# Sharing the query normalisation between the Vector engine and GpSimd, with the value-copy order on the Scalar engine rearranged

A Trainium2 kernel in raw Bass, reviewed for correctness before it was run.

## The reference

~~~python
import numpy as np
import jax
import jax.numpy as jnp
def _softmax(x, axis=-1):
    return jax.nn.softmax(x, axis=axis)
def _gelu(x):
    return jax.nn.gelu(x, approximate=True)
def _silu(x):
    return jax.nn.silu(x)
def _sigmoid(x):
    return jax.nn.sigmoid(x)
def _layernorm(x, axis=-1, eps=1e-05):
    m = jnp.mean(x, axis=axis, keepdims=True)
    v = jnp.var(x, axis=axis, keepdims=True)
    return (x - m) / jnp.sqrt(v + eps)
def _scatter_add(tgt, idx, src, axis=0):
    return tgt.at[idx].add(src)
def _segment_sum(src, seg, n):
    return jax.ops.segment_sum(src, seg, n)
kernel_name = 'mk_audio_tower_d1_tok_audfeat768_r4_106b0e'
def setup_inputs(seed: int=0):
    np.random.seed(seed)
    _w = jnp.asarray
    def _rec_inputs():
        import jax
        import jax.numpy as jnp
        _rk = jax.random.key(seed)
        x = 0.000106427 + 1.00001 * jax.random.normal(jax.random.fold_in(_rk, 1), (16, 750, 192), jnp.float32)
        return x
    x = _rec_inputs()
    def _L0_tok_setup():
        import jax, jax.numpy as jnp
        import numpy as np
        D_MODEL = 192
        SEGMENT_SIZE = 128
        DILATION_RATE = 2
        key = jax.random.key(seed)
        x = jax.random.normal(key, (4, 4096, D_MODEL), dtype=jnp.float32)
        return {'x': x}
    _L0_tok_all = _L0_tok_setup()
    _L0_tok_in = {k: v for k, v in _L0_tok_all.items() if k in ()}
    del _L0_tok_all
    def _L0_attn_setup():
        import jax, jax.numpy as jnp
        import numpy as np
        import math
        DIM = 192
        HEADS = 12
        HEAD_DIM = DIM // HEADS
        key = jax.random.key(seed)
        ks = jax.random.split(key, 9)
        s = 1.0 / math.sqrt(DIM)
        x = jax.random.normal(ks[0], (8, 1024, DIM), dtype=jnp.float32)
        Wq = jax.random.normal(ks[1], (DIM, DIM), dtype=jnp.float32) * s
        bq = jnp.zeros((DIM,), dtype=jnp.float32)
        Wk = jax.random.normal(ks[2], (DIM, DIM), dtype=jnp.float32) * s
        bk = jnp.zeros((DIM,), dtype=jnp.float32)
        Wv = jax.random.normal(ks[3], (DIM, DIM), dtype=jnp.float32) * s
        bv = jnp.zeros((DIM,), dtype=jnp.float32)
        Wp = jax.random.normal(ks[4], (DIM, DIM), dtype=jnp.float32) * s
        bp = jnp.zeros((DIM,), dtype=jnp.float32)
        return {'x': x, 'Wq': Wq, 'bq': bq, 'Wk': Wk, 'bk': bk, 'Wv': Wv, 'bv': bv, 'Wp': Wp, 'bp': bp}
    _L0_attn_all = _L0_attn_setup()
    _L0_attn_in = {k: v for k, v in _L0_attn_all.items() if k in ('Wq', 'bq', 'Wk', 'bk', 'Wv', 'bv', 'Wp', 'bp')}
    del _L0_attn_all
    def _L0_ffn_setup():
        import jax, jax.numpy as jnp
        import numpy as np
        DEPTH = 11
        def _fff_forward(inputs, weights_in, weights_out, depth=DEPTH):
            B, S, _ = inputs.shape
            n_nodes = weights_in.shape[0]
            max_index = n_nodes - 1
            all_logits = jnp.einsum('bsd,nd->bsn', inputs, weights_in)
            def step(prev_idx, _):
                sel = jnp.clip(prev_idx, 0, max_index)
                logits = jnp.take_along_axis(all_logits, sel[..., None], axis=-1)[..., 0]
                new_idx = jnp.clip(2 * sel + 1 + (logits > 0).astype(sel.dtype), 0, max_index)
                return (new_idx, (logits, new_idx))
            idx0 = jnp.zeros((B, S), dtype=jnp.int32)
            _, (logits_seq, idx_seq) = jax.lax.scan(step, idx0, None, length=depth - 1)
            logits = jnp.concatenate([jnp.zeros((1, B, S), all_logits.dtype), logits_seq], axis=0)
            node_idx = jnp.concatenate([idx0[None], idx_seq], axis=0)
            act = jax.nn.gelu(logits, approximate=False)
            onehot = jax.nn.one_hot(node_idx, n_nodes, dtype=act.dtype)
            coeff = jnp.einsum('dbs,dbsn->bsn', act, onehot)
            return jnp.einsum('bsn,nd->bsd', coeff, weights_out)
        key = jax.random.key(seed)
        k1, k2, k3 = jax.random.split(key, 3)
        B, S, D = (4, 1024, 192)
        n_nodes = 2 * DEPTH - 1
        return {'inputs': jax.random.normal(k1, (B, S, D), dtype=jnp.float32), 'weights_in': jax.random.normal(k2, (n_nodes, D), dtype=jnp.float32), 'weights_out': jax.random.normal(k3, (n_nodes, D), dtype=jnp.float32)}
    _L0_ffn_all = _L0_ffn_setup()
    _L0_ffn_in = {k: v for k, v in _L0_ffn_all.items() if k in ('weights_in', 'weights_out')}
    del _L0_ffn_all
    return {'x': x, 'L0_attn_Wq': _L0_attn_in['Wq'], 'L0_attn_bq': _L0_attn_in['bq'], 'L0_attn_Wk': _L0_attn_in['Wk'], 'L0_attn_bk': _L0_attn_in['bk'], 'L0_attn_Wv': _L0_attn_in['Wv'], 'L0_attn_bv': _L0_attn_in['bv'], 'L0_attn_Wp': _L0_attn_in['Wp'], 'L0_attn_bp': _L0_attn_in['bp'], 'L0_ffn_weights_in': _L0_ffn_in['weights_in'], 'L0_ffn_weights_out': _L0_ffn_in['weights_out']}
def reference(x, L0_attn_Wq, L0_attn_bq, L0_attn_Wk, L0_attn_bk, L0_attn_Wv, L0_attn_bv, L0_attn_Wp, L0_attn_bp, L0_ffn_weights_in, L0_ffn_weights_out):
    import jax
    import jax.numpy as jnp
    def _L0_tok_ref(x):
        import jax, jax.numpy as jnp
        import numpy as np
        D_MODEL = 192
        SEGMENT_SIZE = 128
        DILATION_RATE = 2
        B, S, D = x.shape
        pad = -S % SEGMENT_SIZE
        if pad:
            x = jnp.pad(x, ((0, 0), (0, pad), (0, 0)))
        xs = x.reshape(B, -1, SEGMENT_SIZE, D)[:, :, ::DILATION_RATE, :]
        scale = 1.0 / jnp.sqrt(jnp.asarray(D, dtype=x.dtype))
        scores = jnp.einsum('bnqd,bnkd->bnqk', xs, xs) * scale
        attn = jax.nn.softmax(scores, axis=-1)
        out = jnp.einsum('bnqk,bnkd->bnqd', attn, xs)
        return out.reshape(B, -1, D)
    def _L0_attn_ref(x, Wq, bq, Wk, bk, Wv, bv, Wp, bp):
        import jax, jax.numpy as jnp
        import numpy as np
        import math
        DIM = 192
        HEADS = 12
        HEAD_DIM = DIM // HEADS
        B, N, C = x.shape
        H, D = (HEADS, HEAD_DIM)
        q = (x @ Wq.T + bq).reshape(B, N, H, D).transpose(0, 2, 1, 3)
        k = (x @ Wk.T + bk).reshape(B, N, H, D).transpose(0, 2, 1, 3)
        v = (x @ Wv.T + bv).reshape(B, N, H, D).transpose(0, 2, 1, 3)
        q = jax.nn.softmax(q, axis=-1)
        k = jax.nn.softmax(k, axis=-2)
        kv = jnp.einsum('bhnd,bhne->bhde', k, v) / math.sqrt(D)
        out = jnp.einsum('bhnd,bhde->bhne', q, kv)
        out = out.transpose(0, 2, 1, 3).reshape(B, N, C)
        return out @ Wp.T + bp
    def _L0_ffn_ref(inputs, weights_in, weights_out):
        import jax, jax.numpy as jnp
        import numpy as np
        DEPTH = 11
        def _fff_forward(inputs, weights_in, weights_out, depth=DEPTH):
            B, S, _ = inputs.shape
            n_nodes = weights_in.shape[0]
            max_index = n_nodes - 1
            all_logits = jnp.einsum('bsd,nd->bsn', inputs, weights_in)
            def step(prev_idx, _):
                sel = jnp.clip(prev_idx, 0, max_index)
                logits = jnp.take_along_axis(all_logits, sel[..., None], axis=-1)[..., 0]
                new_idx = jnp.clip(2 * sel + 1 + (logits > 0).astype(sel.dtype), 0, max_index)
                return (new_idx, (logits, new_idx))
            idx0 = jnp.zeros((B, S), dtype=jnp.int32)
            _, (logits_seq, idx_seq) = jax.lax.scan(step, idx0, None, length=depth - 1)
            logits = jnp.concatenate([jnp.zeros((1, B, S), all_logits.dtype), logits_seq], axis=0)
            node_idx = jnp.concatenate([idx0[None], idx_seq], axis=0)
            act = jax.nn.gelu(logits, approximate=False)
            onehot = jax.nn.one_hot(node_idx, n_nodes, dtype=act.dtype)
            coeff = jnp.einsum('dbs,dbsn->bsn', act, onehot)
            return jnp.einsum('bsn,nd->bsd', coeff, weights_out)
        return _fff_forward(inputs, weights_in, weights_out)
    h = _L0_tok_ref(x)
    h = h + _L0_attn_ref(_layernorm(h, axis=-1), L0_attn_Wq, L0_attn_bq, L0_attn_Wk, L0_attn_bk, L0_attn_Wv, L0_attn_bv, L0_attn_Wp, L0_attn_bp)
    h = h + _L0_ffn_ref(_layernorm(h, axis=-1), L0_ffn_weights_in, L0_ffn_weights_out)
    return h
_drawn_inputs = setup_inputs
def setup_inputs(seed=0):
    import zlib
    import numpy as np
    out = dict(_drawn_inputs(seed))
    spreads = {'L0_attn_bq': (0.0, 1.837),
     'L0_attn_bk': (0.0, 2.0),
     'L0_attn_bv': (0.0, 0.1),
     'L0_attn_bp': (0.0, 0.1)}
    factors = {}
    for name, (base, spread) in spreads.items():
        noise = np.random.default_rng([zlib.crc32(name.encode()), seed]).standard_normal(out[name].shape)
        drawn = base * np.exp(spread * noise) if base else spread * noise
        out[name] = jnp.asarray(drawn.astype(out[name].dtype))
    for name, factor in factors.items():
        out[name] = (out[name] * factor).astype(out[name].dtype)
    return out
~~~

## The kernel before

This version passed the check below.

Parts that the change does not touch are left out, as marked.

~~~python
import concourse.bass as bass
from concourse import mybir
from contextlib import ExitStack
def audio_tower_kernel(nc, x, Wq, bq, Wk, bk, Wv, bv, Wp, bp, W_in, W_out, out):
    F32, F32R = mybir.dt.float32, mybir.dt.float32r
    ALU = mybir.AluOpType
    ACT = mybir.ActivationFunctionType
    AX = mybir.AxisListType
    NBATCH, ROWS, D = x.shape
    SEGMENT, DILATION = 128, 2
    SEGTOK = SEGMENT // DILATION
    NTOK = -(-ROWS // SEGMENT) * SEGTOK
    P = 128
    NT = NTOK // P
    LAST = (ROWS - (NT - 1) * P * DILATION + DILATION - 1) // DILATION
    HD = 16
    HEADS = D // HD
    CH = D // 2
    GH = CH // HD
    NODES = W_in.shape[0]
    XD = D + NODES
    LEAVES = 32
    PAIRS = NBATCH // 2
    BANK = 512
    PAD = 256
    SCALE = float(D) ** -0.5
    EPS = 1e-5
    TREE_STEPS = 11
    A0 = 128
    B0 = D - A0
    CONSTANTS = 11
    STEPS_AT_END = 5.0
    ctx = ExitStack()
    with ctx:
        def sb(name, shape, dt=F32):
            return ctx.enter_context(nc.sbuf_tensor(name, shape, dt))
        def sem(name):
            return ctx.enter_context(nc.semaphore(name))
# ... lines 39 to 109 left out
        psum = ctx.enter_context(nc.psum_tensor("psum", [P, 8 * BANK], F32))
        def bank(b, n=1):
            return psum[:, b * BANK:(b + n) * BANK]
        def tiles_in(b, width):
            return bank(b, 2).rearrange("p (t c) -> p t c", c=PAD)[:, 0:NT, 0:width]
        yt_ps = [bank(b) for b in (5, 0)]
        x_ch_ps = [bank(6 + c) for c in range(2)]
        k_ps = [bank(3 + c) for c in range(2)]
        qv_ps = bank(5, 3).rearrange("p (t c) -> p t c", c=BANK)
        SW = P + NODES
        s_ps = bank(0)[:, 0:NT * SW].rearrange("p (t c) -> p t c", c=SW)
        coef_ps = [bank(b) for b in (6, 7)]
        k_tok_ps = bank(3, 2).rearrange("p (g x) -> p g x", x=BANK)[:, :, 0:NT * CH].rearrange("p g (t c) -> p t g c", c=CH)
        seg_pt_ps = bank(0)[0:SEGTOK, 0:NT * P].rearrange("p (t c) -> p t c", c=P)
        kv_ps = bank(5)[0:CH, 0:2 * CH].rearrange("p (g c) -> p g c", c=CH)
# ... lines 125 to 136 left out
        w_in_loaded, w_loaded, wp_loaded = sem("w_in_loaded"), sem("w_loaded"), sem("wp_loaded")
        biases_loaded, w_out_loaded = sem("biases_loaded"), sem("w_out_loaded")
        w_transposed, wp_transposed, router_transposed = sem("w_transposed"), sem("wp_transposed"), sem("router_transposed")
        w_in_centred, router_ready, w_high_done = sem("w_in_centred"), sem("router_ready"), sem("w_high_done")
        wp_router_done, setup_dve = sem("wp_router_done"), sem("setup_dve")
        wp_ready, m_const_done, const_ready = sem("wp_ready"), sem("m_const_done"), sem("const_ready")
        x_loaded = [sem("x_loaded0"), sem("x_loaded1")]
        x_ch_done, x_ch_copied = sem("x_ch_done"), sem("x_ch_copied")
        s_done, s_max_done, x_router_copied, s_shifted = sem("s_done"), sem("s_max_done"), sem("x_router_copied"), sem("s_shifted")
        seg_exp_done, seg_pt_done, seg_pt_copied = sem("seg_exp_done"), sem("seg_pt_done"), sem("seg_pt_copied")
        h_done, seg_rz_done, h_copied = sem("h_done"), sem("seg_rz_done"), sem("h_copied")
        stats1_done, moments1_done, var1_done, rstd1_done = sem("stats1_done"), sem("moments1_done"), sem("var1_done"), sem("rstd1_done")
        y_done, y_twice_done = sem("y_done"), sem("y_twice_done")
        yt_done, yt_high_done = sem("yt_done"), sem("yt_high_done")
        yt_low_done = sem("yt_low_done")
        k_done, k_max_done, k_neg_done, k_shift_done = sem("k_done"), sem("k_max_done"), sem("k_neg_done"), sem("k_shift_done")
        k_exp_done, k_tok_done, k_tok_copied, k_rsum_done = sem("k_exp_done"), sem("k_tok_done"), sem("k_tok_copied"), sem("k_rsum_done")
        qv_done, v_copied = sem("qv_done"), sem("v_copied")
        q_max_done, q_shifted, q_exp_done, q_sum_done, q_rsum_done, q_norm_done = (
            sem("q_max_done"), sem("q_shifted"), sem("q_exp_done"), sem("q_sum_done"), sem("q_rsum_done"), sem("q_norm_done"))
        q_ch_done, q_ch_copied = sem("q_ch_done"), sem("q_ch_copied")
        kv_done, kv_masked, mix_done, mix_ready = sem("kv_done"), sem("kv_masked"), sem("mix_done"), sem("mix_ready")
        out_done, h2_done = sem("out_done"), sem("h2_done")
        stats2_done, moments2_done, var2_done, rstd2_done, logits_done = (
            sem("stats2_done"), sem("moments2_done"), sem("var2_done"), sem("rstd2_done"), sem("logits_done"))
        gelu_done, coef_high_done, coef_done = sem("gelu_done"), sem("coef_high_done"), sem("coef_done")
        tree_step = sem("tree_step")
        coef_t_done, coef_t_copied, ffn_done, result_done = sem("coef_t_done"), sem("coef_t_copied"), sem("ffn_done"), sem("result_done")
        wait_passed = sem("wait_passed")
        tokens_kept = sem("tokens_kept")
        stored = sem("stored")
        def wait(eng, semaphore, count):
            if not (isinstance(count, int) and count <= 0):
                eng.wait_ge(semaphore, count)
        def wait_first(eng, semaphore, count):
            eng.wait_ge(semaphore, count)
            eng.nop().then_inc(wait_passed, 1)
        def schedule(eng, slot, looped=PAIRS - 1):
# ... lines 175 to 190 left out
        def stages(b, pair):
            tree = pair if b is None or b[1] == 0 else None
            products = pair if b is None or b[1] == 1 else None
            return tree, products
        def number(batch):
            return 2 * batch[0] + batch[1]
        def ended_before(b, pair):
            if b is None:
                return None if pair is None else (PAIRS - 1, 1)
            if b[1] == 1:
                return b[0], 0
            return None if isinstance(b[0], int) and b[0] == 0 else (b[0] - 1, 1)
        def seg_half(s):
            return slice(s * SEGTOK, (s + 1) * SEGTOK)
        def is_ahead(batch):
            return batch[1] == 1
        def next_ahead(m):
            return None if m is None or m[1] == 1 else (m[0], 1)
        coef4 = coef_split[:, :, :].bitcast(F32R).rearrange("p t (s e l) -> p t s e l", e=2, l=LEAVES)
        coef4_f = coef_split[:, :, :].rearrange("p t (s e l) -> p t s e l", e=2, l=LEAVES)
        coef_twice = coef[:, :, :].unsqueeze(2).to_broadcast([P, 2 * NT, 2, LEAVES])
        block = ctx.enter_context(nc.Block())
        @block.sync
        def _(sp):
            def load_x(batch):
                j, p = batch
                rows = x[bass.ds(number(batch), 1), :, :].rearrange("a r c -> (a r) c")
                whole = rows[0:(NT - 1) * P * DILATION, :].rearrange("(t q s) c -> q t s c", q=P, s=DILATION)
                sp.dma_start(x_tok[p][:, 0:NT - 1, 0:D], whole[:, :, 0, :]).then_inc(x_loaded[p], 16)
                rest = rows[(NT - 1) * P * DILATION:ROWS, :].rearrange("(q s) c -> q s c", s=DILATION)
                sp.dma_start(x_tok[p][0:LAST, NT - 1, 0:D], rest[:, 0, :]).then_inc(x_loaded[p], 16)
            sp.dma_start(w_in[:, :], W_in).then_inc(w_in_loaded, 16)
            sp.wait_ge(tiles_cleared, 2)
            load_x((0, 0))
            sp.dma_start(wp_nat[:, :, :], Wp.rearrange("(h o) i -> o h i", h=2)).then_inc(wp_loaded, 16)
            for col, b in ((bp_col, bp), (bv_col, bv), (bk_col, bk)):
                sp.dma_start(col[:, :], b.rearrange("(g c) -> c g", g=2),
# ... lines 228 to 234 left out
            for s in range(4):
                at = s * LEAVES
                sp.dma_start(w_out_raw[at:at + NODES - 1, :], W_out[1:NODES, :]).then_inc(w_out_loaded, 16)
                sp.dma_start(w_out_raw[at + NODES - 1:at + NODES - 1 + NODES - first, :],
                             W_out[NODES - 1:NODES, :].to_broadcast([NODES - first, D])).then_inc(w_out_loaded, 16)
            def store(pair):
                sp.wait_ge(result_done, 2 * (pair + 1))
                dst = out[bass.ds(2 * pair, 2), :, :].rearrange("a (t q) c -> q (a t) c", q=P)
                sp.dma_start(dst, result[:, :, :]).then_inc(stored, 16)
            def slot(b, n, m, pair):
                if n is not None and not (isinstance(n[0], int) and n[0] + 1 >= PAIRS):
                    sp.wait_ge(h_done, number(n) + 1)
                    load_x((n[0] + 1, n[1]))
                if stages(b, pair)[1] is not None:
# ... lines 249 to 252 left out
        def _(pool):
            for i in range(2):
                nc.gpsimd.memset(x_tok[i][:, NT - 1, 0:D], 0.0).then_inc(tiles_cleared, 1)
            nc.gpsimd.memset(ident[:, :], 0.0).then_inc(const_built, 1)
            nc.gpsimd.memset(head_mask[:, :], float(HD) ** -0.5).then_inc(const_built, 1)
            pool.wait_ge(const_built, 2)
            nc.gpsimd.affine_select(out=ident[:, :], in_=ident[:, :], compare_op=ALU.not_equal, fill=1.0,
# ... lines 260 to 263 left out
            nc.gpsimd.affine_select(out=heads, in_=heads, compare_op=ALU.is_ge, fill=0.0, base=0,
                                    pattern=[[-HD, GH], [0, HD]], channel_multiplier=1).then_inc(const_built, 1)
            pool.wait_ge(const_built, 3)
            nc.gpsimd.affine_select(out=heads, in_=heads, compare_op=ALU.is_ge, fill=0.0, base=HD - 1,
                                    pattern=[[HD, GH], [0, HD]], channel_multiplier=-1).then_inc(const_built, 1)
            nc.gpsimd.memset(seg_pt[:, :, :], 0.0).then_inc(const_built, 1)
            for i in range(2):
# ... lines 271 to 276 left out
            HALF = NODES // 2
# ... lines 278 to 284 left out
            def tree_paths(pair):
# ... lines 286 to 288 left out
                for k, (lo, hi) in enumerate(((3, 7), (7, 15), (15, NODES))):
                    kids = reach[:, :, lo:hi].rearrange("p t (n c) -> p t n c", c=2)
                    step(pair, 2 + k, nc.gpsimd.tensor_tensor(kids, kids, twice(reach[:, :, (lo - 1) // 2:(hi - 1) // 2]), ALU.mult))
                step(pair, 5, nc.gpsimd.tensor_tensor(tail1[:, :], reach[:, :, HALF], reach[:, :, 5], ALU.add))
                step(pair, 6, nc.gpsimd.tensor_tensor(tail2[:, :], tail1[:, :], reach[:, :, 6], ALU.add))
            def tree_coefficients(pair):
                pool.wait_ge(gelu_done, pair + 1)
                wait(pool, coef_done, pair)
                head = coef[:, :, 0:NODES - 1].rearrange("p t (n c) -> p t n c", c=2)
                step(pair, 7, nc.gpsimd.tensor_tensor(head, child, twice(gelu[:, :, 0:HALF]), ALU.mult))
                step(pair, 8, nc.gpsimd.tensor_tensor(reach[:, :, NODES - 1], reach[:, :, NODES - 1], tail2[:, :], ALU.add))
                step(pair, 9, nc.gpsimd.tensor_tensor(coef[:, :, NODES - 1:NODES - 1 + NODES - HALF], reach[:, :, HALF:NODES],
                                                      gelu[:, :, HALF:NODES], ALU.mult))
                step(pair, 10, nc.gpsimd.tensor_scalar(tail1[:, :], gelu[:, :, NODES - 1], STEPS_AT_END, None, ALU.mult))
                step(pair, 11, nc.gpsimd.tensor_tensor(coef[:, :, LEAVES - 2], coef[:, :, LEAVES - 2], tail1[:, :], ALU.add))
            def second_moments(b):
                wait_first(pool, moments2_done, NT * (number(b) + 1))
                nc.gpsimd.tensor_scalar(var2[:, :], moments2[:, :, 1], EPS, None, ALU.add).then_inc(var2_done, 1)
                pool.wait_ge(var2_done, number(b) + 1)
                nc.gpsimd.tensor_tensor(rstd2[:, :], var2[:, :], minus_half[:, :], ALU.pow).then_inc(rstd2_done, 1)
                pool.wait_ge(rstd2_done, number(b) + 1)
                wait(pool, gelu_done, b[0])
                nc.gpsimd.tensor_tensor(logits[:, b[1], :, :], h2_ext[:, b[1], :, D:XD],
                                        rstd2[:, :].unsqueeze(2).to_broadcast([P, NT, NODES]),
                                        ALU.mult).then_inc(logits_done, 1)
            def slot(b, n, m, pair):
                tree, _ = stages(b, pair)
                if tree is not None:
                    wait_first(pool, h2_done, 2 * (2 * tree + 1))
                    if not (isinstance(tree, int) and tree == 0):
                        wait_first(pool, result_done, 2 * tree)
                    nc.gpsimd.tensor_copy(kept[:, :, :], h2_ext[:, 0, :, 0:D]).then_inc(tokens_kept, 1)
                ended = ended_before(b, pair)
                if ended is not None:
                    second_moments(ended)
                if tree is not None:
                    tree_paths(tree)
                if n is not None:
                    wait_first(pool, moments1_done, NT * (number(n) + 1))
                    nc.gpsimd.tensor_scalar(var1[:, :], moments1[:, :, 1], EPS, None, ALU.add).then_inc(var1_done, 1)
                    pool.wait_ge(var1_done, number(n) + 1)
                    nc.gpsimd.tensor_tensor(rstd1[:, :], var1[:, :], minus_half[:, :], ALU.pow).then_inc(rstd1_done, 1)
                if b is not None:
                    pool.wait_ge(q_rsum_done, number(b) + 1)
                    wait(pool, q_ch_done, 2 * number(b))
                    for g in range(2):
                        h = slice(g * CH, (g + 1) * CH)
                        nc.gpsimd.tensor_tensor(q_norm[:, :, h].rearrange("p t (h c) -> p t h c", c=HD),
                                                q_exp[:, :, h].rearrange("p t (h c) -> p t h c", c=HD),
                                                q_rsum[:, :, g * GH:(g + 1) * GH].unsqueeze(3).to_broadcast([P, NT, GH, HD]),
                                                ALU.mult).then_inc(q_norm_done, 1)
                if n is not None:
                    wait_first(pool, y_done, NT * (number(n) + 1))
                    nc.gpsimd.tensor_copy(y[:, :, D:2 * A0], y[:, :, A0:D]).then_inc(y_twice_done, 1)
                if tree is not None:
                    tree_coefficients(tree)
            schedule(pool, slot)
        @block.scalar
        def _(act):
            for i, w in enumerate((Wq, Wv, Wk)):
                rows = w.rearrange("(h o) i -> o h i", h=2)
                act.dma_start(w_nat[:, i, :, 0:D], rows).then_inc(w_loaded, 16)
                act.dma_start(w_nat[:, i, :, D:2 * A0], rows[:, :, A0:D]).then_inc(w_loaded, 16)
            def copy_tokens(batch):
                for c in range(2):
                    act.wait_ge(x_ch_done, 2 * number(batch) + c + 1)
                    nc.scalar.activation(x_ch[:, c, :, 0:P],
                                         x_ch_ps[c][0:CH, 0:NT * P].rearrange("p (t c) -> p t c", c=P),
                                         ACT.Copy).then_inc(x_ch_copied, 1)
            def coefficients_high(pair):
                act.wait_ge(tree_step, TREE_STEPS * (pair + 1))
                nc.scalar.activation(coef4[:, :, :, 0, :], coef_twice, ACT.Copy).then_inc(coef_high_done, 1)
            def slot(b, n, m, pair):
                tree, products = stages(b, pair)
                if b is not None:
                    for c in range(2):
                        act.wait_ge(yt_done, 2 * number(b) + c + 1)
                        nc.scalar.activation(yt[:, c, :], yt_ps[c][:, 0:NT * P], ACT.Copy).then_inc(yt_high_done, 1)
                if m is not None and not is_ahead(m):
                    copy_tokens(m)
                if n is None and m is not None:
                    act.wait_ge(w_transposed, 1)
                    for a in range(2):
                        nc.scalar.activation(w_hi[:, a, :].rearrange("p (m o) -> p m o", m=3), w_ps[:, a],
                                             ACT.Copy).then_inc(w_high_done, 1)
                if n is not None:
                    act.wait_ge(seg_rz_done, number(n) + 1)
                    for t in range(NT):
                        nc.scalar.activation(h_ext[n[1]][:, t, :], h_ps[:, t, 0:XD], ACT.Copy,
                                             scale=seg_rz[:, t:t + 1]).then_inc(h_copied, 1)
                if products is not None and b is not None:
                    coefficients_high(pair)
                if b is not None:
                    act.wait_ge(k_shift_done, number(b) + 1)
                    for g in range(2):
                        nc.scalar.activation(k_exp[:, g, :], k_ps[g][0:CH, 0:NT * P], ACT.Exp,
                                             bias=k_shift[:, g:g + 1],
                                             accum_out=k_sum[:, g:g + 1]).then_inc(k_exp_done, 1)
                if b is not None:
                    act.wait_ge(q_shifted, NT * number(b) + 1)
                    nc.scalar.activation(v_tok[:, 0, :], qv_ps[:, 0, D:2 * D], ACT.Copy).then_inc(v_copied, 1)
                    def copy_values():
                        act.wait_ge(q_shifted, NT * (number(b) + 1))
                        nc.scalar.activation(v_tok[:, 1:NT, :], qv_ps[:, 1:NT, D:2 * D], ACT.Copy).then_inc(v_copied, 1)
                    act.wait_ge(k_tok_done, number(b) + 1)
                    nc.scalar.activation(k_tok[:, :, :].rearrange("p t (g c) -> p t g c", c=CH), k_tok_ps, ACT.Copy).then_inc(k_tok_copied, 1)
                    copy_values()
                    nc.scalar.activation(q_exp[:, :, :], q_exp[:, :, :], ACT.Exp).then_inc(q_exp_done, 1)
                if tree is not None:
                    act.wait_ge(logits_done, 2 * pair + 2)
                    nc.scalar.activation(gelu[:, :, :], logits[:, :, :, :].rearrange("p b t n -> p (b t) n"),
                                         ACT.Gelu).then_inc(gelu_done, 1)
                if products is not None and b is None:
                    coefficients_high(pair)
                if b is not None:
                    for g in range(2):
                        act.wait_ge(q_ch_done, 2 * number(b) + g + 1)
                        nc.scalar.activation(q_ch[:, g, :], q_ch_ps[g][0:CH, 0:NT * P], ACT.Copy).then_inc(q_ch_copied, 1)
                if products is not None:
                    for i in range(2):
                        act.wait_ge(coef_t_done, 2 * pair + i + 1)
                        nc.scalar.activation(coef_t[:, i, :], coef_ps[i][:, 0:NT * P], ACT.Copy).then_inc(coef_t_copied, 1)
                if m is not None:
                    act.wait_ge(s_shifted, 2 * (number(m) + 1))
                    nc.scalar.activation(seg_p[:, :, :], seg_p[:, :, :], ACT.Exp, scale=SCALE).then_inc(seg_exp_done, 1)
                if next_ahead(m) is not None:
                    copy_tokens(next_ahead(m))
                if m is not None:
                    if n is None:
                        act.wait_ge(const_built, CONSTANTS)
                    act.wait_ge(seg_pt_done, number(m) + 1)
                    for s in range(2):
                        h = seg_half(s)
                        nc.scalar.activation(seg_pt[h, :, h], seg_pt_ps[:, :, h], ACT.Copy).then_inc(seg_pt_copied, 1)
            schedule(act, slot)
        @block.vector
        def _(dve):
# ... lines 426 to 431 left out
            step(nc.vector.tensor_reduce(w_in_sum[:, :], w_in[:, :], AX.X, ALU.add))
            step(nc.vector.tensor_scalar(w_in_mean[:, :], w_in_sum[:, :], 1.0 / D, None, ALU.mult))
            nc.vector.tensor_scalar(w_in_c[:, :], w_in[:, :], w_in_mean[:, 0:1], None, ALU.subtract).then_inc(w_in_centred, 1)
            dve.wait_ge(router_transposed, 1)
            nc.vector.tensor_copy(x_ch[:, :, :, P:P + NODES],
                                  router_ps.unsqueeze(2).to_broadcast([CH, 2, NT, NODES])).then_inc(router_ready, 1)
            nc.vector.tensor_copy(router[:, :, :], router_ps).then_inc(router_ready, 1)
            def split_weights():
# ... lines 440 to 473 left out
            def slot(b, n, m, pair):
                nb = None if b is None else number(b)
                nn = None if n is None else number(n)
                _, products = stages(b, pair)
                nm = None if m is None else number(m)
                def add_residual(first, end):
                    dve.wait_ge(out_done, NT * nb + end)
                    nc.vector.tensor_tensor(h2_ext[:, b[1], first:end, :], out_ps[:, first:end, :], h_ext[b[1]][:, first:end, :],
                                            ALU.add).then_inc(h2_done, 1)
                def normalise():
                    dve.wait_ge(rstd1_done, nn + 1)
                    wait(dve, yt_done, 2 * nn)
                    for t in range(NT):
                        nc.vector.tensor_scalar(y[:, t, 0:D], h_ext[n[1]][:, t, 0:D], moments1[:, t, 0:1], rstd1[:, t:t + 1],
                                                ALU.subtract, ALU.mult).then_inc(y_done, 1)
                def shift_queries(t):
                    dve.wait_ge(qv_done, NT * nb + t + 1)
                    q_ps = qv_ps[:, t, 0:D].rearrange("p (h c) -> p h c", c=HD)
                    nc.vector.tensor_reduce(q_max[:, t, :], q_ps, AX.X, ALU.max).then_inc(q_max_done, 1)
                    dve.wait_ge(q_max_done, NT * nb + t + 1)
                    nc.vector.tensor_tensor(q_exp[:, t, :].rearrange("p (h c) -> p h c", c=HD), q_ps,
                                            q_max[:, t, :].unsqueeze(2).to_broadcast([P, HEADS, HD]),
                                            ALU.subtract).then_inc(q_shifted, 1)
                if b is not None:
                    dve.wait_ge(yt_high_done, 2 * nb + 1)
                    nc.vector.tensor_tensor(yt[:, 2, :], yt_ps[0][:, 0:NT * P], yt[:, 0, :].bitcast(F32),
                                            ALU.subtract).then_inc(yt_low_done, 1)
                    dve.wait_ge(yt_high_done, 2 * nb + 2)
                    low = yt[B0:P, 1, :]
                    nc.vector.tensor_tensor(low, yt_ps[1][B0:P, 0:NT * P], low.bitcast(F32), ALU.subtract).then_inc(yt_low_done, 1)
                if n is not None:
                    dve.wait_ge(h_done, nn + 1)
                    nc.vector.reciprocal(seg_rz[:, :], h_ps[:, :, XD]).then_inc(seg_rz_done, 1)
                ended = ended_before(b, pair)
                if ended is not None:
                    dve.wait_ge(h2_done, 2 * (number(ended) + 1))
                    moments(h2_ext[:, ended[1]], stats2, stats2_done, moments2, moments2_done, number(ended) + 1)
                if b is not None:
                    for g in range(2):
                        dve.wait_ge(k_done, 2 * nb + g + 1)
                        nc.vector.tensor_reduce(k_max[:, g:g + 1], k_ps[g][0:CH, 0:NT * P], AX.X, ALU.max).then_inc(k_max_done, 1)
                    dve.wait_ge(k_max_done, 2 * (nb + 1))
                    nc.vector.scalar_tensor_tensor(k_neg[:, :], k_max[:, :], -1.0, bk_col[:, :],
                                                   ALU.mult, ALU.subtract).then_inc(k_neg_done, 1)
                    dve.wait_ge(k_neg_done, nb + 1)
                    nc.vector.tensor_tensor(k_shift[:, :], k_neg[:, :], bk_col[:, :], ALU.add).then_inc(k_shift_done, 1)
                    wait(dve, q_norm_done, 2 * nb)
                    for t in range(NT):
                        shift_queries(t)
                if n is not None:
                    dve.wait_ge(h_copied, NT * (nn + 1))
                    moments(h_ext[n[1]], stats1, stats1_done, moments1, moments1_done, nn + 1)
                if b is not None:
                    dve.wait_ge(q_exp_done, nb + 1)
                    nc.vector.tensor_reduce(q_sum[:, :, :], by_head(q_exp[:, :, :]), AX.X, ALU.add).then_inc(q_sum_done, 1)
                    dve.wait_ge(kv_done, nb + 1)
                    nc.vector.tensor_tensor(kv[:, :, :], kv_ps, head_mask[:, :].unsqueeze(1).to_broadcast([CH, 2, CH]),
                                            ALU.mult).then_inc(kv_masked, 1)
                    dve.wait_ge(q_sum_done, nb + 1)
                    nc.vector.reciprocal(q_rsum[:, :, :], q_sum[:, :, :]).then_inc(q_rsum_done, 1)
                    nc.vector.reciprocal(k_rsum[:, :], k_sum[:, :]).then_inc(k_rsum_done, 1)
                if products is not None:
                    dve.wait_ge(coef_high_done, pair + 1)
                    nc.vector.tensor_tensor(coef4[:, :, :, 1, :], coef_twice, coef4_f[:, :, :, 0, :],
                                            ALU.subtract).then_inc(coef_done, 1)
                if n is not None and products is None:
                    normalise()
                if b is not None:
                    dve.wait_ge(mix_done, nb + 1)
                    dve.wait_ge(k_rsum_done, nb + 1)
                    for g in range(2):
                        nc.vector.scalar_tensor_tensor(mix[:, g, :], mix_ps[:, g, :], k_rsum[:, g:g + 1], m_const[:, g, :],
                                                       ALU.mult, ALU.add).then_inc(mix_ready, 1)
                if m is not None:
                    dve.wait_ge(s_done, NT * (nm + 1))
                    for s in range(2):
                        h = seg_half(s)
                        nc.vector.tensor_reduce(s_max[h, :], s_ps[h, :, h], AX.X, ALU.max).then_inc(s_max_done, 1)
                    nc.vector.tensor_copy(x_tok[m[1]][:, :, D:XD], s_ps[:, :, P:P + NODES]).then_inc(x_router_copied, 1)
                    dve.wait_ge(s_max_done, 2 * (nm + 1))
                    for s in range(2):
                        h = seg_half(s)
                        nc.vector.tensor_tensor(seg_p[h, :, :], s_ps[h, :, h],
                                                s_max[h, :].unsqueeze(2).to_broadcast([SEGTOK, NT, SEGTOK]),
                                                ALU.subtract).then_inc(s_shifted, 1)
                if n is not None and products is not None:
                    normalise()
                if products is not None:
                    dve.wait_ge(ffn_done, pair + 1)
                    dve.wait_ge(tokens_kept, pair + 1)
                    wait(dve, stored, pair * 16)
                    nc.vector.tensor_tensor(result[:, 0:NT, :], ffn_ps[:, 0:NT], kept[:, :, :], ALU.add).then_inc(result_done, 1)
                    nc.vector.tensor_tensor(result[:, NT:2 * NT, :], ffn_ps[:, NT:2 * NT], h2_ext[:, 1, :, 0:D],
# ... lines 567 to 570 left out
                if b is not None:
                    wait(dve, logits_done, nb - 1)
                    if b[1] == 0:
                        wait(dve, tokens_kept, b[0])
                    else:
                        wait(dve, result_done, 2 * b[0])
                    add_residual(0, NT - 1)
                if b is not None:
# ... lines 579 to 585 left out
        def _(pe):
# ... lines 587 to 621 left out
            HIGH_A, B_CHUNK, LOW_A = range(3)
# ... lines 623 to 627 left out
            def slot(b, n, m, pair):
# ... lines 629 to 632 left out
                def keys(g):
                    for i, (c, w, a) in enumerate(passes):
                        if g == 0 and i == 0:
                            pe.wait_ge(yt_high_done, 2 * nb + 1)
                        if g == 0 and c == LOW_A:
                            pe.wait_ge(yt_low_done, 2 * nb + 1)
                        if g == 0 and c == B_CHUNK:
                            pe.wait_ge(yt_low_done, 2 * nb + 2)
                        at = 2 * D + g * CH
                        last_ = nc.tensor.matmul(k_ps[g][0:CH, 0:NT * P], w[:, a, at:at + CH], yt[:, c, :],
# ... lines 643 to 667 left out
                if b is not None:
                    pe.wait_ge(y_twice_done, nb + 1)
                    if isinstance(b[0], int) and nb == 0:
                        pe.wait_ge(const_ready, 1)
                    if b[1] == 0:
                        wait(pe, result_done, 2 * (b[0] - 1))
                    transposes(yt_ps[0], [y[:, t, 0:A0] for t in range(NT)], P).then_inc(yt_done, 1)
                    if n is not None:
# ... lines 676 to 682 left out
                if n is not None:
# ... lines 684 to 687 left out
                    pe.wait_ge(x_router_copied, nn + 1)
                    wait(pe, h2_done, 2 * (nn - 1))
                    for t in range(NT):
                        last_ = nc.tensor.matmul(h_ps[:, t, :], seg_pt[:, t, :], x_tok[n[1]][:, t, :], start=True, stop=True)
# ... lines 692 to 703 left out
                if b is not None:
                    for g in range(2):
                        pe.wait_ge(k_exp_done, 2 * nb + g + 1)
                        for t in range(NT):
                            last_ = nc.tensor.transpose(k_tok_ps[:, t, g, :], k_exp[:, g, t * P:(t + 1) * P],
                                                        ident[0:CH, 0:CH])
                    last_.then_inc(k_tok_done, 1)
                if m is not None:
                    scores(0)
                    scores(1)
                if b is not None:
                    pe.wait_ge(k_tok_copied, nb + 1)
                    pe.wait_ge(v_copied, 2 * (nb + 1))
                    for g in range(2):
                        h = slice(g * CH, (g + 1) * CH)
                        for t in range(NT):
                            last_ = nc.tensor.matmul(kv_ps[:, g, :], v_tok[:, t, h], k_tok[:, t, h],
                                                     start=(t == 0), stop=(t == NT - 1))
                    last_.then_inc(kv_done, 1)
                if m is not None:
                    scores(2)
                if b is not None:
                    pe.wait_ge(kv_masked, nb + 1)
                    for g in range(2):
                        last_ = nc.tensor.matmul(mix_ps[:, g, :], kv[:, g, :], wp_ext[:, g, :], start=True, stop=True)
                    last_.then_inc(mix_done, 1)
                    for g in range(2):
                        pe.wait_ge(q_norm_done, 2 * nb + g + 1)
                        transposes(q_ch_ps[g], [q_norm[:, t, g * CH:(g + 1) * CH] for t in range(NT)], CH).then_inc(q_ch_done, 1)
                ahead = next_ahead(m)
                if ahead is not None:
                    token_transposes(ahead)
                if products is not None:
                    pe.wait_ge(coef_done, pair + 1)
                    for i in range(2):
                        transposes(coef_ps[i], [coef_split[:, i * NT + t, :] for t in range(NT)], P).then_inc(coef_t_done, 1)
                if b is not None:
                    pe.wait_ge(q_ch_copied, 2 * (nb + 1))
                    pe.wait_ge(mix_ready, 2 * (nb + 1))
                    if n is not None:
                        pe.wait_ge(h_copied, NT * (nn + 1))
                    mixed(0)
                if products is not None:
                    pe.wait_ge(coef_t_copied, 2 * pair + 2)
                    if isinstance(pair, int) and pair == 0:
                        pe.wait_ge(const_ready, 2)
                    if b is not None:
                        pe.wait_ge(mix_ready, 2 * (nb + 1))
                    for t in range(2 * NT):
                        last_ = nc.tensor.matmul(ffn_ps[:, t, :], coef_t[:, t // NT, t % NT * P:(t % NT + 1) * P], w_out_split[:, :],
# ... lines 754 to 768 left out
            schedule(pe, slot)
    return nc
_INS = ["x", "L0_attn_Wq", "L0_attn_bq", "L0_attn_Wk", "L0_attn_bk", "L0_attn_Wv", "L0_attn_bv", "L0_attn_Wp",
        "L0_attn_bp", "L0_ffn_weights_in", "L0_ffn_weights_out"]
def kernel(**inputs):
# ... lines 774 to 779 left out
    for name in _INS:
        a = _np.ascontiguousarray(inputs[name])
        arrays[f"in_{name}_dram"] = a
        args.append(nc.dram_tensor(f"in_{name}_dram", a.shape, _mybir.dt.from_np(a.dtype), kind="ExternalInput").ap())
    batches, rows, width = inputs["x"].shape
    tokens = -(-rows // 128) * 64
    args.append(nc.dram_tensor("out_0_dram", (batches, tokens, width), _mybir.dt.float32, kind="ExternalOutput").ap())
# ... lines 787 to 790 left out
~~~

## The change

The change shortens the chain from the query softmax sums to the query transposes by letting two engines normalise one column half each. The Vector engine takes group 0 right after computing the reciprocals, and GpSimd takes group 1, with one completion semaphore per half. The Scalar engine now copies all value tiles but the last in one instruction before the key-token copy. Only the last tile's copy remains after it.

~~~diff
--- before.py
+++ after.py
@@ -151,10 +151,10 @@
         yt_low_done = sem("yt_low_done")
         k_done, k_max_done, k_neg_done, k_shift_done = sem("k_done"), sem("k_max_done"), sem("k_neg_done"), sem("k_shift_done")
         k_exp_done, k_tok_done, k_tok_copied, k_rsum_done = sem("k_exp_done"), sem("k_tok_done"), sem("k_tok_copied"), sem("k_rsum_done")
         qv_done, v_copied = sem("qv_done"), sem("v_copied")
-        q_max_done, q_shifted, q_exp_done, q_sum_done, q_rsum_done, q_norm_done = (
-            sem("q_max_done"), sem("q_shifted"), sem("q_exp_done"), sem("q_sum_done"), sem("q_rsum_done"), sem("q_norm_done"))
+        q_max_done, q_shifted, q_exp_done, q_sum_done, q_rsum_done, q_norm0_done, q_norm1_done = (
+            sem("q_max_done"), sem("q_shifted"), sem("q_exp_done"), sem("q_sum_done"), sem("q_rsum_done"), sem("q_norm0_done"), sem("q_norm1_done"))
         q_ch_done, q_ch_copied = sem("q_ch_done"), sem("q_ch_copied")
         kv_done, kv_masked, mix_done, mix_ready = sem("kv_done"), sem("kv_masked"), sem("mix_done"), sem("mix_ready")
         out_done, h2_done = sem("out_done"), sem("h2_done")
         stats2_done, moments2_done, var2_done, rstd2_done, logits_done = (
@@ -205,8 +205,13 @@
         def is_ahead(batch):
             return batch[1] == 1
         def next_ahead(m):
             return None if m is None or m[1] == 1 else (m[0], 1)
+        def normalise_queries(vec, g):
+            h = slice(g * CH, (g + 1) * CH)
+            return vec.tensor_tensor(q_norm[:, :, h].rearrange("p t (h c) -> p t h c", c=HD),
+                                     q_exp[:, :, h].rearrange("p t (h c) -> p t h c", c=HD),
+                                     q_rsum[:, :, g * GH:(g + 1) * GH].unsqueeze(3).to_broadcast([P, NT, GH, HD]), ALU.mult)
         coef4 = coef_split[:, :, :].bitcast(F32R).rearrange("p t (s e l) -> p t s e l", e=2, l=LEAVES)
         coef4_f = coef_split[:, :, :].rearrange("p t (s e l) -> p t s e l", e=2, l=LEAVES)
         coef_twice = coef[:, :, :].unsqueeze(2).to_broadcast([P, 2 * NT, 2, LEAVES])
         block = ctx.enter_context(nc.Block())
@@ -330,14 +335,9 @@
                     nc.gpsimd.tensor_tensor(rstd1[:, :], var1[:, :], minus_half[:, :], ALU.pow).then_inc(rstd1_done, 1)
                 if b is not None:
                     pool.wait_ge(q_rsum_done, number(b) + 1)
                     wait(pool, q_ch_done, 2 * number(b))
-                    for g in range(2):
-                        h = slice(g * CH, (g + 1) * CH)
-                        nc.gpsimd.tensor_tensor(q_norm[:, :, h].rearrange("p t (h c) -> p t h c", c=HD),
-                                                q_exp[:, :, h].rearrange("p t (h c) -> p t h c", c=HD),
-                                                q_rsum[:, :, g * GH:(g + 1) * GH].unsqueeze(3).to_broadcast([P, NT, GH, HD]),
-                                                ALU.mult).then_inc(q_norm_done, 1)
+                    normalise_queries(nc.gpsimd, 1).then_inc(q_norm1_done, 1)
                 if n is not None:
                     wait_first(pool, y_done, NT * (number(n) + 1))
                     nc.gpsimd.tensor_copy(y[:, :, D:2 * A0], y[:, :, A0:D]).then_inc(y_twice_done, 1)
                 if tree is not None:
@@ -384,16 +384,15 @@
                         nc.scalar.activation(k_exp[:, g, :], k_ps[g][0:CH, 0:NT * P], ACT.Exp,
                                              bias=k_shift[:, g:g + 1],
                                              accum_out=k_sum[:, g:g + 1]).then_inc(k_exp_done, 1)
                 if b is not None:
-                    act.wait_ge(q_shifted, NT * number(b) + 1)
-                    nc.scalar.activation(v_tok[:, 0, :], qv_ps[:, 0, D:2 * D], ACT.Copy).then_inc(v_copied, 1)
-                    def copy_values():
-                        act.wait_ge(q_shifted, NT * (number(b) + 1))
-                        nc.scalar.activation(v_tok[:, 1:NT, :], qv_ps[:, 1:NT, D:2 * D], ACT.Copy).then_inc(v_copied, 1)
+                    act.wait_ge(q_shifted, NT * number(b) + NT - 1)
+                    nc.scalar.activation(v_tok[:, 0:NT - 1, :], qv_ps[:, 0:NT - 1, D:2 * D], ACT.Copy).then_inc(v_copied, 1)
                     act.wait_ge(k_tok_done, number(b) + 1)
-                    nc.scalar.activation(k_tok[:, :, :].rearrange("p t (g c) -> p t g c", c=CH), k_tok_ps, ACT.Copy).then_inc(k_tok_copied, 1)
-                    copy_values()
+                    nc.scalar.activation(k_tok[:, :, :].rearrange("p t (g c) -> p t g c", c=CH), k_tok_ps,
+                                         ACT.Copy).then_inc(k_tok_copied, 1)
+                    act.wait_ge(q_shifted, NT * (number(b) + 1))
+                    nc.scalar.activation(v_tok[:, NT - 1, :], qv_ps[:, NT - 1, D:2 * D], ACT.Copy).then_inc(v_copied, 1)
                     nc.scalar.activation(q_exp[:, :, :], q_exp[:, :, :], ACT.Exp).then_inc(q_exp_done, 1)
                 if tree is not None:
                     act.wait_ge(logits_done, 2 * pair + 2)
                     nc.scalar.activation(gelu[:, :, :], logits[:, :, :, :].rearrange("p b t n -> p (b t) n"),
@@ -516,9 +515,10 @@
                     nc.vector.scalar_tensor_tensor(k_neg[:, :], k_max[:, :], -1.0, bk_col[:, :],
                                                    ALU.mult, ALU.subtract).then_inc(k_neg_done, 1)
                     dve.wait_ge(k_neg_done, nb + 1)
                     nc.vector.tensor_tensor(k_shift[:, :], k_neg[:, :], bk_col[:, :], ALU.add).then_inc(k_shift_done, 1)
-                    wait(dve, q_norm_done, 2 * nb)
+                    wait(dve, q_norm0_done, nb)
+                    wait(dve, q_norm1_done, nb)
                     for t in range(NT):
                         shift_queries(t)
                 if n is not None:
                     dve.wait_ge(h_copied, NT * (nn + 1))
@@ -530,8 +530,11 @@
                     nc.vector.tensor_tensor(kv[:, :, :], kv_ps, head_mask[:, :].unsqueeze(1).to_broadcast([CH, 2, CH]),
                                             ALU.mult).then_inc(kv_masked, 1)
                     dve.wait_ge(q_sum_done, nb + 1)
                     nc.vector.reciprocal(q_rsum[:, :, :], q_sum[:, :, :]).then_inc(q_rsum_done, 1)
+                    dve.wait_ge(q_rsum_done, nb + 1)
+                    wait(dve, q_ch_done, 2 * nb)
+                    normalise_queries(nc.vector, 0).then_inc(q_norm0_done, 1)
                     nc.vector.reciprocal(k_rsum[:, :], k_sum[:, :]).then_inc(k_rsum_done, 1)
                 if products is not None:
                     dve.wait_ge(coef_high_done, pair + 1)
                     nc.vector.tensor_tensor(coef4[:, :, :, 1, :], coef_twice, coef4_f[:, :, :, 0, :],
@@ -727,9 +730,9 @@
                     for g in range(2):
                         last_ = nc.tensor.matmul(mix_ps[:, g, :], kv[:, g, :], wp_ext[:, g, :], start=True, stop=True)
                     last_.then_inc(mix_done, 1)
                     for g in range(2):
-                        pe.wait_ge(q_norm_done, 2 * nb + g + 1)
+                        pe.wait_ge((q_norm0_done, q_norm1_done)[g], nb + 1)
                         transposes(q_ch_ps[g], [q_norm[:, t, g * CH:(g + 1) * CH] for t in range(NT)], CH).then_inc(q_ch_done, 1)
                 ahead = next_ahead(m)
                 if ahead is not None:
                     token_transposes(ahead)
~~~

## The check

The check is the build for the chip, then a run in the instruction-level simulator with its race detector on. The run must end, and the outputs must be finite and agree with the reference within bounds. The ways it can end:

A. it passes
B. a data race: two accesses to the same memory (SBUF, PSUM or DRAM) that nothing orders, a PSUM bank conflict among them
C. a semaphore race: a wait that different increments can meet, or an increment or clear that is not ordered with a wait and can change what the wait sees
D. deadlock or hang: instructions wait on each other for ever, whether the build finds the cycle, the simulator stops, or the run times out
E. NaN or inf turns up in an output or on the way
F. wrong values: finite, but they differ from the reference by more than the check allows
G. a read of memory that was never written or still holds another tile's data, or an access out of bounds
H. the build refuses the kernel: no space, an operand or instruction that the hardware rules do not allow, or a check of the builder such as low-precision accumulation
I. the chip stops the program with an error

## The review, before the run

Sizes: ROWS 750 gives NTOK 384 and NT 3. D is 192, CH 96, HD 16, GH 6 and HEADS 12.

**q_norm halves.** `normalise_queries` writes columns 0:96 on Vector and 96:192 on GpSimd.
- The two writes are unordered but share no byte. The halves interleave per tile, so a checker that used bounding ranges would complain.
- The earlier version already had GpSimd writing half 1 while PE read half 0 per tile, after only `2 * nb + g + 1`. It passed, so interleaving is tolerated.
- Reuse of `q_norm`: both engines wait for `q_ch_done` at 2·nb. PE adds two per batch, so the previous batch's transposes have finished.

**Semaphores.** `q_norm0_done` is raised only by Vector and `q_norm1_done` only by GpSimd, once per batch each.
- PE waits `(q_norm0_done, q_norm1_done)[g]` at nb+1. Vector waits for both at nb before `shift_queries`. At batch 0 that wait is skipped.
- Keeping one shared counter would have let either engine's increment meet PE's first wait; the split avoids this.

**q_exp, q_sum and q_rsum.**
- Vector reads `q_exp` after `q_exp_done`, and `q_rsum` after its own `dve.wait_ge(q_rsum_done, nb + 1)`. That closes the same-engine read-after-write, which the Trainium skill's Vector engine page says the pipeline drain does not cover.
- The next `q_exp` write, in `shift_queries`, follows both norm waits. Scalar's in-place Exp follows `q_shifted`.
- The next `q_rsum` write comes later on Vector, so it too follows GpSimd's read.

**Lost transitivity.** PE's group 0 transposes no longer follow GpSimd's work of that slot.
- They need only half 0 and a free `q_ch_ps[0]`, whose bank definition is left out.
- PE has already waited for `k_tok_copied`, `v_copied` and `kv_masked`, which cover the visible keys, qv and kv banks.
- Group 1 still waits on GpSimd before anything later on PE.

**Value copies.** The first copy reads banks 5 and 6 after `NT * number(b) + NT - 1`, which is 3nb+2, so Vector has finished with tiles 0 and 1.
- Vector may still be reading tile 2, but that is bank 7. Its copy waits for 3nb+3.
- `v_copied` still rises by two per batch, and its first increment now promises more than before. PE's kv matmul needs 2(nb+1) before it overwrites bank 5.
- `v_tok` reuse: a new `q_shifted` comes after Vector's wait on the previous `kv_done`, so PE's reads are over.

**Deadlock.** Scalar now needs two shifted tiles before the k_tok copy.
- From the k_tok transposes to PE's `v_copied` wait, the visible PE code holds only transposes and scores. All qv matmuls therefore precede the transposes.
- `k_exp` is issued on Scalar before the value copy. Shifting needs `qv_done`, Vector's own maximum and the previous batch's two norm semaphores. No cycle appears.
- Vector's new `q_ch_done` wait at 2·nb is already met once `kv_done` nb+1 arrives, since PE transposed the earlier batch before that kv.
- `k_rsum` moves slightly later but waits on nothing new from this batch's PE output.

**Operands.** Each has three free dimensions, [3, 6, 16]. Vector already runs an equivalent `tensor_tensor` shape on `coef4`. All operands span all 128 partitions, so both inputs start in one quadrant. `q_rsum[:, :, g * GH:(g + 1) * GH]` stays inside 12 heads.

**Numerics.** The arithmetic is the same fp32 multiply, so no new NaN or rounding source appears. The added semaphore leaves the count below the 256 on the core, of which some are reserved.

**Least trusted place.** The early start of PE's group 0 transposes into `q_ch_ps[0]`, because its bank and neighbouring hidden waits are unseen. A stale `q_norm_done` in omitted lines would also stop the build, but the diff shows every visible use replaced.

Chances: A 92%, B 3%, C 1%, D 1%, E 0.3%, F 0.7%, G 0.5%, H 1.3%, I 0.2%.

Forecast: A

## The result

The version passed the check.

## Which parts matter

Each of these was run through the same check:

- the change without its part at lines 388 to 395 (from `act.wait_ge(q_shifted, NT * number(b) + 1)`) of the kernel before: passed the check

## Why

The version passed, so no listed failure occurred in the simulator. The one run with a part left out dropped the Scalar-engine block and kept the old value-copy order, and it passed too. So the query split does not depend on the new copy order. The new copy order without the split was not run, and no slip named below was run.

**Two producers of `q_norm`.** Vector writes columns 0:96 and GpSimd writes columns 96:192.
- Each raises its own semaphore once per batch, and PE waits with `pe.wait_ge((q_norm0_done, q_norm1_done)[g], nb + 1)`.
- With one shared counter, GpSimd's increment could have met PE's wait for group 0 while Vector was still writing it. That would be an ambiguous wait and a race on half 0.

**`q_rsum` on its own engine.** Vector writes `q_rsum` and reads it in the new multiply.
- `dve.wait_ge(q_rsum_done, nb + 1)` stands between the two.
- Program order alone does not cover a read after a write on that engine. Without the line, the multiply could have read the previous batch's reciprocals.

**Reuse of `q_norm` and `q_exp`.**
- Both writers of `q_norm` wait for `q_ch_done` at 2·nb, and PE adds two per batch. The previous transposes have therefore ended.
- The next `q_exp` write is in `shift_queries`. It follows `wait(dve, q_norm0_done, nb)` and `wait(dve, q_norm1_done, nb)`, so GpSimd's read of half 1 is over.
- Other printed waits, such as the one on `out_done` in `add_residual`, may also order that read. Whether removing the `q_norm1_done` wait would fail is not settled.

**Wider value copy.** `qv_ps` puts tile t in bank 5 + t, so the first copy now reads banks 5 and 6.
- Its wait rose with it, to `NT * number(b) + NT - 1`, which is 3nb+2. By then Vector has finished reading tiles 0 and 1, and PE had written both.
- Vector may still be reading tile 2, but that is bank 7.
- Had the wait stayed at 3nb+1, Scalar could have read bank 6 while Vector was reducing tile 1 there, or before PE had written it. The Trainium skill's PSUM page counts two engines reading one bank and quadrant as a collision.

**PE's kv write to bank 5.** It waits for `v_copied` at 2(nb+1). Scalar still raises that twice per batch, so the count holds although each increment now covers different tiles.

**Earlier start of group 0 on PE.** These transposes no longer wait for GpSimd's earlier work in the slot.
- In the printed code, what GpSimd waited for before normalising was mostly raised by Vector: `h2_done`, `result_done`, `moments2_done`, `moments1_done` and `q_rsum_done`.
- In Vector's code `q_norm0_done` comes after `q_sum`, the `kv` mask and the moments of `n`, which themselves follow `h_copied`. So most of that ordering survives.

**No cycle.** In Scalar's code `k_exp` comes first, then the wait for 3nb+2, then the wait for `k_tok_done`.
- Vector's shifts need `qv_done`, its own maxima and the previous batch's two norm semaphores. The wait printed at PE's key transposes is on `k_exp_done`.
- Vector's new wait on `q_ch_done` concerns the previous batch, which PE transposed before the `kv_done` that Vector has already awaited.

The bank of `q_ch_ps` and PE's qv matmuls are in lines left out. For them the pass is the evidence.

## On a chip

The pass gives no chip timing: the Trainium skill's SBUF page says a Vector instruction with two SBUF inputs and a GpSimd instruction that reads SBUF lock each other out of a shared port. If the two halves meet, one may block, so the speed gain is open. No hardware run is shown for correctness either.

## The review in hindsight

The forecast was right. The deciding step was "the split avoids this", said of the two semaphores, together with the 3nb+2 count that keeps Scalar off the bank Vector is still reading. The run without the Scalar block passed, which fits the review's treatment of the two parts as separate.

One step stopped early. The least trusted place, "The early start of PE's group 0 transposes", was left open because its bank and the neighbouring waits are unseen. The printed code narrows it. GpSimd cannot touch PSUM, and its visible waits before normalising are mostly on semaphores that Vector raises. Vector's own order carries that over to `q_norm0_done`. Listing those waits would have suggested that little PSUM ordering could be lost, though `gelu_done` comes from Scalar and some GpSimd lines are left out.

## What to carry to other kernels

When work that one engine did in two steps is shared between two engines, give each producer its own semaphore and recount every wait, including those that guard the inputs' next write. On the engine that now consumes its own result, look for an explicit wait between write and read. When one instruction is widened over more PSUM banks, check that its wait covers every tile it now reads, because two engines reading one bank and quadrant at once already collide. List what the old wait ordered in passing, and check which other chain still carries it.
